# A change to a kernel

A Trainium2 kernel in raw Bass. Each change is traced through the code before it is run; then its result is given, and at the end why.

## The inputs

From the reference program:

~~~python
kernel_name = 'mk_gnn_preln_d4_gnn_r32_5a5eee'
~~~

The reference program's inputs, by name, type and shape:

~~~text
x: float32 [50000, 128]
src: int32 [50000]
dst: int32 [50000]
edge_weight: float32 [50000]
L0_gnn_W1: float32 [128, 128]
L0_gnn_b1: float32 [128]
L0_gnn_W2: float32 [128, 128]
L0_gnn_b2: float32 [128]
L1_gnn_W: float32 [128, 256]
L1_gnn_b: float32 [128]
L2_gnn_W_self1: float32 [128, 256]
L2_gnn_W_neigh1: float32 [128, 256]
L2_gnn_b1: float32 [256]
L2_gnn_W_self2: float32 [256, 128]
L2_gnn_W_neigh2: float32 [256, 128]
L2_gnn_b2: float32 [128]
L3_gnn_We1: float32 [257, 128]
L3_gnn_be1: float32 [128]
L3_gnn_We2: float32 [128, 128]
L3_gnn_be2: float32 [128]
L3_gnn_Wu1: float32 [256, 128]
L3_gnn_bu1: float32 [128]
L3_gnn_Wu2: float32 [128, 128]
L3_gnn_bu2: float32 [128]
L3_gnn_gamma: float32 [128]
L3_gnn_beta: float32 [128]
~~~

## The kernel

This version passes the check below. Parts that the changes do not touch are left out, as marked.

~~~python
from contextlib import ExitStack
import concourse.bass as bass
# ... lines 3 to 8 stand in the diff
ds = bass.ds
P = 128
NODES = 50000
EDGES = 50000
BLOCKS = 392
TILES = 392
NP = BLOCKS * P
PAD_NODE = NP - 1
STEPS = TILES + BLOCKS
# ... lines 18 to 20 left out
CH = 4
CHUNKS = TILES // CH
NLOADS = 24
TABW = [512, STEPS - 512, TILES]
Q4 = 4
BC = BLOCKS // Q4
GROUPS = BLOCKS // Q4
TURNS = GROUPS // 2
RING = 32
GC = 4
AGR = 52
W4 = Q4 * P
FULL = NODES // W4
REST = (NODES - FULL * W4) // Q4
EPS = 1e-5
LEADE = 7
assert STEPS % US == 0 and WINS == GROUPS and TILES == GC * GROUPS and FULL == GROUPS - 1 and NODES % Q4 == 0
class Chain:
    def __init__(self, eng, sem):
        self.eng, self.sem, self.done, self.i, self.k, self.per = eng, sem, 0, None, 0, 0
# ... lines 41 to 46 left out
    def mark(self, ins):
        ins.then_inc(self.sem, 1)
        if self.i is None:
            self.done += 1
            return self.done
        self.k += 1
        return self.i, self.per, self.done - self.first * self.per + self.k
    def made(self, less):
        if self.i is None:
            return self.done - less
        return self.i, self.per, self.done - self.first * self.per + self.k - less
    def after(self, mark):
        if not isinstance(mark, int):
            mark = mark[0] * mark[1] + mark[2]
        self.eng.wait_ge(self.sem, mark)
    def link(self, ins):
        self.after(self.mark(ins))
def staggered(eng, parts, chain=None, links=0):
    most = max(lag for lag, _ in parts)
    first = max(1, (most + 3) // 2)
    first += (TURNS - first) % 2
    for n in range(2 * first):
        for lag, do in parts:
            if n >= lag:
                do(*divmod(n - lag, 2))
    with eng.Fori(first, TURNS - 1, 2) as i:
        if chain:
            chain.turn(i, 2 * links, first)
        for b in range(4):
            for lag, do in parts:
                back, parity = divmod(b - lag, 2)
                do(i + back, parity)
        if chain:
            chain.over(TURNS)
    for n in range(GROUPS, GROUPS + most):
        for lag, do in parts:
            if n - lag < GROUPS:
                do(*divmod(n - lag, 2))
def program(nc, a, out):
    with ExitStack() as ctx, ExitStack() as early:
        def sb(name, shape, dt=F32):
            return ctx.enter_context(nc.sbuf_tensor(name, shape, dt))
        def tmp(name, shape, dt=F32):
            return early.enter_context(nc.sbuf_tensor(name, shape, dt))
        def sem(name):
            return ctx.enter_context(nc.semaphore(name))
        def pair(name):
            return [sem(f"{name}{k}") for k in range(2)]
        def dram(name, shape, dt=F32):
            return nc.dram_tensor(name, shape, dt).ap()
# ... lines 97 to 103 stand in the diff
        deg_row = dram("deg_row", [BLOCKS, P])
        steps_d = dram("message_steps", [1, WINS, STEPW], I32)
        def rows(t, g):
            return t[0:(t.shape[0] // W4) * W4, :].rearrange("(g p j) d -> g p (j d)", j=Q4, p=P)[g]
        def node_rows(t, r):
            return t[ds(r, W4), :].rearrange("(p j) d -> p (j d)", j=Q4)
        def q(t):
            return t.rearrange("p (j d) -> p j d", j=Q4)
        def four(t):
            return t[:, :].rearrange("p (o d) -> p o d", o=1).broadcast_to([P, Q4, P])
# ... lines 114 to 119 stand in the diff
        tab_p = sb("tab_p", [1, WINS, STEPW], I32)
        tab_a = sb("tab_a", [1, WINS, 4], I32)
        tab_w = sb("tab_w", [1, GROUPS + 6], I32); tab_s = sb("tab_s", [1, GROUPS], I32); tab_t0 = sb("tab_t0", [1, WINS + 2], I32)
        six = [sb(f"six{k}", [P, 8 * GC], I32) for k in range(2)]
        dix = [sb(f"dix{k}", [P, 8 * GC], I32) for k in range(2)]
        w1 = sb("w1", [P, P]); w2 = sb("w2", [P, P]); wlT = sb("wlT", [P, 2, P])
        w31 = sb("w31", [P, 2, 2 * P])
        ws1, wn1 = w31[:, 0, :], w31[:, 1, :]
        w42 = sb("w42", [P, 2, 2, P])
        we1 = sb("we1", [P, 2, P])
        wu1 = sb("wu1", [P, 2, P]); wu2 = sb("wu2", [P, P])
        b1col = sb("b1col", [P, 2]); bu1col = sb("bu1col", [P, 1])
        b1bc = sb("b1bc", [P, P]); we1c = sb("we1c", [P, P])
        wm = sb("wm", [P, P]); cm = sb("cm", [1, P])
        b2bc = sb("b2bc", [P, P]); gam = sb("gam", [P, P]); bet = sb("bet", [P, P]); lbbc = sb("lbbc", [P, P])
        sb2bc = sb("sb2bc", [P, P]); be1bc = sb("be1bc", [P, P]); bu2bc = sb("bu2bc", [P, P])
        XB = sb("XB", [P, 2, W4]); Z = sb("Z", [P, 2, W4]); HO = sb("HO", [P, 2, W4]); HT = sb("HT", [P, 2, W4])
        T12 = sb("T12", [P, 2, 2, W4]); T1 = T12[:, :, 0, :]; T2 = T12[:, :, 1, :]; src2T = sb("src2T", [P, TILES], I32)
        MV = sb("MV", [P, 2, Q4, 2]); ST = sb("ST", [P, 2, Q4, 6]); SC = sb("SC", [P, 2, Q4]); BI = sb("BI", [P, 2, Q4]); SD = sb("SD", [P, 2, Q4]); epsc = sb("epsc", [P, 1])
        src_o = tmp("src_o", [P, TILES], I32); dst_o = tmp("dst_o", [P, TILES], I32); ew_o = tmp("ew_o", [P, TILES])
        iota_i = tmp("iota_i", [P, STEPS], I32); iota_h = tmp("iota_h", [P, BLOCKS], F16)
        upper = tmp("upper", [P, P]); upper_h = tmp("upper_h", [P, P], F16)
        lower_h = tmp("lower_h", [P, P], F16); ones_h = tmp("ones_h", [P, P], F16)
        part_i = tmp("part_i", [P, 1], I32); part_f = tmp("part_f", [P, 1])
        cut_i = tmp("cut_i", [P, TILES], I32); cut_j = tmp("cut_j", [P, TILES], I32)
        slo = tmp("slo", [P, TILES]); shi = tmp("shi", [P, TILES])
        dlo = tmp("dlo", [P, TILES]); dhi = tmp("dhi", [P, TILES + 1])
        oh_lo = tmp("oh_lo", [P, 4, P], F16); oh_hi = tmp("oh_hi", [P, 4, BLOCKS], F16)
        sg_lo = tmp("sg_lo", [P, 4, P], F16)
        steps_c = tmp("steps_c", [P, BLOCKS]); steps_d2 = tmp("steps_d2", [P, BLOCKS]); dmat = tmp("dmat", [P, P])
        mvx = tmp("mvx", [P, BLOCKS, 2])
        oh_bk = tmp("oh_bk", [P, 2 * CH, BLOCKS], F16)
        junk = tmp("junk", [P, 2, BLOCKS])
        deg = tmp("deg", [P, BLOCKS]); dego = tmp("dego", [P, BLOCKS]); degr = tmp("degr", [P, BLOCKS]); dclamp = tmp("dclamp", [P, BLOCKS])
        cnt = tmp("cnt", [BC, Q4]); cntk = tmp("cntk", [BC, 1]); big = tmp("big", [BC, 1]); cum = tmp("cum", [BC, Q4]); tile_id = tmp("tile_id", [BC, Q4])
        pair_in = tmp("pair_in", [BC, 2]); rho = tmp("rho", [BC, Q4]); before = tmp("before", [BC, Q4])
        before_i = tmp("before_i", [BC, Q4], I32); first = tmp("first", [BC, Q4]); start = tmp("start", [BC, Q4])
        diag = tmp("diag", [BC, BC, Q4]); diag1 = tmp("diag1", [BC, BC]); blk = tmp("blk", [BC, Q4])
        tri = tmp("tri", [BC, BC]); prec = tmp("prec", [BC, BC]); perm = tmp("perm", [BC, Q4, BLOCKS])
        dT = tmp("dT", [BC, 2, W4]); blkrep = tmp("blkrep", [BC, Q4, P]); nblk = tmp("nblk", [BC, Q4, P])
        dgT = tmp("dgT", [BC, W4])
        ge = tmp("ge", [BC, 512])
        b_row = tmp("b_row", [P, STEPS]); t_bc = tmp("t_bc", [BC, STEPS]); t_cl = tmp("t_cl", [1, STEPS])
        ls_row = tmp("ls_row", [1, TILES]); ls_i = tmp("ls_i", [1, TILES], I32)
        t_i = tmp("t_i", [1, STEPS], I32); b_i = tmp("b_i", [1, STEPS], I32)
        t16 = tmp("t16", [1, WINS], I32); b15_i = tmp("b15_i", [1, STEPS], I32)
        half_i = tmp("half_i", [1, 2 * WINS + 2], I32); bank_i = tmp("bank_i", [1, 2 * WINS + 2], I32); slot_f = tmp("slot_f", [1, 2 * WINS + 2]); wrap = tmp("wrap", [1, 2 * WINS + 2])
        high = tmp("high", [1, 2, WINS], I32)
        m_f = tmp("m_f", [1, STEPS])
        posf = tmp("posf", [P, 2 * CH])
        pos_i = [tmp(f"pos_i{k}", [P, CH], I32) for k in range(2)]
        pack = [tmp(f"pack{k}", [P, CH, 4], I32) for k in range(2)]
        e_in = tmp("e_in", [BC, Q4, P * 4], I32); e_f = tmp("e_f", [BC, P]); e_dst = tmp("e_dst", [BC, Q4, P])
# ... lines 173 to 178 stand in the diff
        early.close()
        AG = sb("AG", [P, (AGR + 1) * W4])
        M = sb("M", [P, RING, P]); OH = sb("OH", [P, 2 * US, P])
        H = sb("H", [P, 2, 2, W4])
        ES = sb("ES", [P, 2, W4])
        RB = [w42[0:1, :, :, :].rearrange("p h k d -> p (h k d)"), w31[0:1, :, :].rearrange("p h d -> p (h d)")]
        banks = ctx.enter_context(nc.psum_tensor("banks", [P, 8 * W4], F32))
        ps = [banks[:, k * W4:(k + 1) * W4] for k in range(8)]
        pt = ps[4]
        lanes_p, b1_p, b2_p, lb_p = (ps[7][:, k * P:(k + 1) * P] for k in range(4))
        s_clamp = sem("degrees_clamped"); s_pow = sem("roots_made"); s_norm = sem("norms_made"); s_sb = sem("sign_biases_made"); s_sg = sem("signs_made"); s_df = sem("steps_differenced"); s_const = sem("consts_made"); s_cv = sem("consts_cast"); s_load = sem("edges_loaded")
        s_pad = sem("padding_set"); s_w = sem("weights_loaded")
        s_oh = sem("hist_onehots"); s_hist = sem("hist_columns")
        s_deg = sem("degrees_read"); s_cnt = sem("block_counts")
        s_cd = sem("count_diag"); s_cr = sem("count_rows"); s_pr = sem("precedence"); s_ro = sem("rank_sums")
        s_pm = sem("permutation"); s_dt = sem("degrees_turned"); s_dd = sem("degrees_turned_read"); s_dp = sem("degrees_permuted")
        s_dg = sem("degree_rank_order"); s_dgt = sem("degree_rows"); s_dgc = sem("degree_rows_read"); s_dr = sem("degree_rows_stored")
        s_tabm = sem("table_products"); s_tabr = sem("table_reads"); s_ge = sem("table_masks")
        s_diag = sem("diag_made"); s_base = sem("rank_bases"); s_rk = sem("rank_onehots")
        s_rank = sem("rank_products"); s_rr = sem("rank_reads"); s_pack = pair("rows_packed")
        s_scat = pair("rows_placed"); s_el = sem("sorted_loaded"); s_ec = sem("sorted_cast")
        s_et = sem("sorted_turned"); s_er = sem("sorted_read"); s_sel = sem("tile_masks"); s_selm = sem("tile_products")
        s_rel = sem("walk_ready"); s_wt = sem("weights_turned"); s_ezero = sem("message_tail_zeroed"); s_tq = sem("message_steps_stored"); s_steps = sem("message_steps_loaded")
        tiles_ready = sem("tiles_ready"); win_done = sem("windows_done"); oh_ready = sem("onehots_ready")
        ev_act = sem("sums_copied"); ev_first = sem("first_sums_copied")
        chunk_in = [sem(f"chunk_gathered{k}") for k in range(RING // GC)]
# ... lines 205 to 210 stand in the diff
        s_row = sem("rows_scaled")
        s_es = sem("edges_summed"); s_gl = sem("messages_made")
        in_ = pair("rows_loaded"); late = pair("late_loaded")
        st = pair("table_stored"); sv = pair("state_stored"); sh = pair("turned_stored")
        est = pair("messages_stored"); etl = pair("messages_loaded")
# ... lines 216 to 223 stand in the diff
            return i * TURN[w][min(d, 6)] + TURNS * sum(TURN[w][:d])
        def need(eng, s, value):
            if not isinstance(value, int) or value > 0:
                eng.wait_ge(s, value)
        def settled(eng, d):
            for what, sems in (("st", st), ("sv", sv), ("sh", sh)):
                for k in range(2):
                    need(eng, sems[k], turns(d + 1, what))
# ... lines 232 to 236 left out
        def held(i, b):
            k = i % (AGR // 2)
            return AG[:, ds(k * (2 * W4) + b * W4, W4)]
        def Z4(i, b):
            k = i % 2
            return H[:, :, :, :].rearrange("p k b d -> p (k b d)")[:, ds(k * (2 * W4) + b * W4, W4)]
        def half_of(d, b, k):
            if d == 4:
                return [ps[7 - 3 * h].rearrange("p (j k d) -> p j k d", j=2, k=2)[:, :, k, :] for h in range(2)]
            return [banks[:, 5 * W4:7 * W4].rearrange("p (j k d) -> p j k d", j=Q4, k=2)[:, :, k, :]]
# ... lines 247 to 254 left out
        def stand(eng):
            eng.sem_inc(paced, 1)
        @block.sync
        def _(sp):
# ... lines 259 to 290 left out
            def rest(d):
                return (a["x"] if d < 6 else out)[FULL * W4:NODES].rearrange("(p j) d -> p (j d)", j=Q4)
# ... lines 293 to 296 left out
            def load0(i, b, free):
# ... lines 298 to 300 left out
                if isinstance(g, int) and g == FULL:
                    sp.dma_start(XB[0:REST, b, :], rest(0)).then_inc(in_[b], 16)
                    return
                sp.dma_start(XB[:, b, :], rows(a["x"], g)).then_inc(in_[b], 16)
            def store0(i, b):
                sp.wait_ge(s_t1, 2 * i + b + 1)
                stand(sp)
                sp.dma_start(rows(tabs[0], 2 * i + b), T1[:, b, :]).then_inc(st[b], 16)
# ... lines 309 to 314 left out
            for k in range(2):
                sp.wait_ge(s_scat[k], 16 * TILES // 2)
# ... lines 317 to 322 left out
            def placed(d, table, buf, ready, done):
                def do(i, b):
                    g = 2 * i + b
                    sp.wait_ge(ready[0], g + (at(d, ready[1]) + 1))
                    stand(sp)
                    sp.dma_start(node_rows(table, spot(g, FULL)), buf[:, b, :]).then_inc(done[b], 16)
                return do
            def whole_rows(d, table, buf, ready, done):
                def do(i, b):
                    g = 2 * i + b
                    sp.wait_ge(ready[0], g + (at(d, ready[1]) + 1))
                    stand(sp)
                    sp.dma_start(table[g], Z4(i, b) if buf is H else buf[:, b, :]).then_inc(done[b], 16)
                return do
            def loaded(d, table, buf, free, done):
                def do(i, b):
                    g = 2 * i + b
                    need(sp, free[0], g + (at(d, free[1]) - 1))
                    stand(sp)
                    sp.dma_start(buf[:, b, :] if len(buf.shape) == 3 else buf[:, b, 0, :], table[g]).then_inc(done[b], 16)
                return do
# ... lines 344 to 359 stand in the diff
            def placed5(i, b):
                g = 2 * i + b
                sp.wait_ge(s_t1, g + (at(5, "t1") + 1))
                stand(sp)
                sp.wait_ge(s_t2, g + (at(5, "t2") + 1))
                stand(sp)
                sp.dma_start(node_rows(pairs.rearrange("(n k) d -> n (k d)", k=2), spot(g, FULL)), both(b)).then_inc(st[b], 16)
            kept(3, "sv", sv)
            kept(3, "sh", sh)
            staggered(sp, [(0, loaded(4, h3_d, Z, (s_mma, "mma"), in_)), (0, loaded(4, states[3], XB, (s_t2, "t2"), late)),
                           (2, whole_rows(4, states[4], T2, (s_t2, "t2"), sv)), (2, placed(4, tabs[0], T1, (s_t1, "t1"), st))])
            kept(4, "sv", sv)
            staggered(sp, [(0, loaded(5, states[4], XB, (s_row, "row"), in_)), (1, whole_rows(5, states[5], H, (s_var, "var"), sv)),
                           (3, placed5)])
            kept(5, "sv", sv)
            kept(5, "sh", sh)
# ... lines 376 to 379 left out
            def store_edges(i, b):
                c = 2 * i + b
                sp.wait_ge(s_gl, c + 1)
                stand(sp)
                sp.dma_start(e_d.rearrange("(c t p) d -> c p t d", t=GC, p=P)[c], q(ES[:, b, :])).then_inc(est[b], 16)
            def load_edges(i, b):
                w = 2 * i + b
                for k in range(2):
                    if isinstance(w, int):
# ... lines 389 to 396 left out
            def late6(i, b):
# ... lines 398 to 400 left out
                sp.dma_start(XB[:, b, :], states[5][g]).then_inc(late[b], 16)
# ... lines 402 to 407 left out
            def store6(i, b):
# ... lines 409 to 411 left out
                if isinstance(g, int) and g == FULL:
                    sp.dma_start(rest(6), T2[0:REST, b, :]).then_inc(st[b], 16)
                    return
                sp.dma_start(node_rows(out, spot(g, FULL - 1)), T2[:, b, :]).then_inc(st[b], 16)
            staggered(sp, [(LEADE + 3, load6), (0, store_edges), (5, load_edges), (LEADE + 5, late6), (LEADE + 7, store6)])
            for k in range(2):
                sp.wait_ge(st[k], turns(7, "st"))
        @block.gpsimd
        def _(pool):
# ... lines 421 to 451 left out
            def lists(turn, h, both):
                col = turn * (16 * GC) + h * (8 * GC)
# ... lines 454 to 458 left out
            def phase(ph, table):
                for k in range(2):
                    pool.wait_ge(st[k], turns(ph + 1, "st"))
# ... lines 462 to 522 left out
        def _(act):
# ... lines 524 to 546 left out
            def deviations(d, free):
                def do(i, b):
# ... lines 549 to 552 left out
                    nc.scalar.activation(SD[:, b, :], MV[:, b, :, 1], ACT.Sqrt, bias=epsc[:, 0:1]).then_inc(s_sd, 1)
# ... lines 554 to 567 left out
            def turned_stored(d, table):
                def do(i, b):
# ... lines 570 to 572 left out
                    act.dma_start(table[g], HT[:, b, :]).then_inc(sh[b], 16)
                return do
            def product(d):
                def do(i, b):
                    g = 2 * i + b
                    act.wait_ge(s_mm, g + (at(d, "mm") + 1))
# ... lines 579 to 583 left out
                    last.then_inc(s_t1, 1)
                return do
            def sums(ph):
                def do(i, b):
# ... lines 588 to 595 left out
                    copy(AG[:, ds(spot[2], W4)], banks[:, ds(spot[0], W4)]).then_inc(ev_first, 1)
                    copy(AG[:, ds(spot[3], W4)], banks[:, ds(spot[1], W4)]).then_inc(ev_act, 1)
                return do
            def signs(i, b):
                g = 2 * i + b
                for c in range(CH):
                    col = g * CH + c
# ... lines 603 to 605 left out
                    nc.scalar.activation(sg_hi[:, c, :], iota_f[:, 0:BLOCKS], ACT.Sign, bias=shi[:, ds(col, 1)]).then_inc(s_sg, 1)
# ... lines 607 to 611 left out
            nc.scalar.activation(sdx[:, :], mvx[:, :, 1], ACT.Sqrt, bias=epsc[:, 0:1]).then_inc(s_pow, 1)
            act.wait_ge(s_norm, 1)
            def rows0(i, b):
# ... lines 615 to 617 left out
                if isinstance(g, int) and g == FULL:
                    act.dma_start(XB[0:REST, b, :], a["x"][FULL * W4:NODES].rearrange("(p j) d -> p (j d)", j=Q4)).then_inc(in_[b], 16)
                    return
                act.dma_start(XB[:, b, :], rows(a["x"], g)).then_inc(in_[b], 16)
# ... lines 622 to 630 left out
            def hidden4(i, b):
# ... lines 632 to 636 left out
                nc.scalar.activation(H[:, b, 1, :], ps[6], ACT.Relu, bias=b1col[:, 1:2]).then_inc(s_hid, 1)
# ... lines 638 to 646 left out
            def hidden6(i, b):
# ... lines 648 to 651 left out
                nc.scalar.activation(H[:, b, 1, :], ps[5], ACT.Gelu, bias=bu1col[:, 0:1]).then_inc(s_hid, 1)
            def copied6(i, b):
# ... lines 654 to 658 left out
                copy(T1[:, b, :], held(i, b)).then_inc(s_pre, 1)
# ... lines 660 to 662 left out
        def _(pe):
            mm = nc.tensor.matmul
# ... lines 665 to 671 left out
            mm(ps[7][0:1, P:2 * P], be2col[:, :], wu1[:, 1, :], start=True, stop=True).then_inc(s_wt, 1)
            for k in range(2):
                mm(ps[k][:, 0:BLOCKS], zero_h[:, 0:P], oh_bk[:, 0, :], start=True, stop=False, skip_group_check=True)
            def counted(i, b):
                g = 2 * i + b
                for c in range(CH):
# ... lines 678 to 680 left out
                    mm(ps[0][:, 0:BLOCKS], sg_lo[:, c, :], sg_hi[:, c, :], start=False, stop=False, skip_group_check=True).then_inc(s_hist, 1)
# ... lines 682 to 684 left out
            mm(ps[5][:, 0:BLOCKS], dmat[:, :], steps_c[:, :], start=True, stop=True).then_inc(s_df, 1)
# ... lines 686 to 698 left out
            mm(ps[3][0:BC, 0:BC], ones[0:BC, 0:BC], diag1[:, :], start=True, stop=True).then_inc(s_cr, 1)
            pe.wait_ge(s_pr, 1)
            mm(ps[2][0:BC, 8:10], prec[:, :], pair_in[:, :], start=True, stop=True).then_inc(s_ro, 1)
# ... lines 702 to 717 left out
            def ranked(i, b):
                g = 2 * i + b
                for k in range(CH):
# ... lines 721 to 724 left out
                    mm(bank, ones_h[:, :], oh_bk[:, (c - 1) % (2 * CH), :], start=False, stop=False, skip_group_check=True)
                    mm(bank, lower_h[:, :], oh_bk[:, (c - 2) % (2 * CH), :], start=False, stop=False, skip_group_check=True)
                    mm(bank, upper_h[:, :], oh_bk[:, c, :], start=False, stop=False, skip_group_check=True).then_inc(s_rank, 1)
            def turn_rows(d, src_):
                def do(i, b):
# ... lines 730 to 735 left out
                    if d == 4:
                        need(pe, s_t1, g + (at(4, "t1") - 2))
                        need(pe, s_t2, g + (at(4, "t2") - 2))
# ... lines 739 to 742 left out
            def products(d, w):
                def do(i, b):
                    g = 2 * i + b
                    pe.wait_ge(s_ht, g + (at(d, "ht") + 1))
                    need(pe, s_t1, g + at(d, "t1") - (1 if d < 2 else 0))
                    if d in (2, 5):
                        need(pe, s_t2, g + at(d, "t2"))
                    for j in range(Q4):
                        lhs = q(HT[:, b, :])[:, j, :]
                        if d < 2:
# ... lines 753 to 759 stand in the diff
            pe.wait_ge(s_t1, GROUPS)
            n = 0
            for kind in range(3):
                w = TABW[kind]
                if kind >= 2:
                    pe.wait_ge(s_tabr, kind - 1)
                for c in range(Q4):
                    pe.wait_ge(s_ge, n + 1)
                    n += 1
                    mm(ps[6 + kind % 2][:, 0:w], ones[0:BC, :], ge[:, 0:w], start=(c == 0), stop=(c == Q4 - 1)).then_inc(s_tabm, 1)
# ... lines 770 to 774 left out
            for c in range(Q4):
                pe.wait_ge(s_sel, 2 * c + 1)
                for h, (lo, hi) in enumerate(((0, 512), (512, STEPS))):
                    last = mm(ps[2 + h][:, 0:hi - lo], e_dst[:, c, :], sel[:, 0, lo:hi], start=(c == 0), stop=False)
                last.then_inc(s_selm, 1)
                pe.wait_ge(s_sel, 2 * c + 2)
                for h, (lo, hi) in enumerate(((0, 512), (512, STEPS))):
                    last = mm(ps[2 + h][:, 0:hi - lo], nblk[:, c, :], sel[:, 1, lo:hi], start=False, stop=(c == Q4 - 1))
                last.then_inc(s_selm, 1)
            pe.wait_ge(s_rel, 1)
            def walk(ph):
# ... lines 786 to 792 left out
                def do(i, b):
# ... lines 794 to 803 left out
                    if ph < 5:
                        pe.wait_ge(tiles_ready, ((v[15] >> 16) & 511) + (TILES * ph + 1))
# ... lines 806 to 820 left out
            def hidden4(i, b):
                g = 2 * i + b
                pe.wait_ge(s_ht, g + (at(4, "ht") + 1))
                pe.wait_ge(in_[b], turns(4, "in", i) + 16)
# ... lines 825 to 829 left out
            def out4(i, b):
                g = 2 * i + b
                pe.wait_ge(s_hid, g + (at(4, "hid") + 1))
                pe.wait_ge(s_ht, g + (at(4, "ht") + 3) if not isinstance(g, int) else at(4, "ht") + min(g + 3, GROUPS))
                need(pe, s_t1, g + at(4, "t1"))
                need(pe, s_t2, g + at(4, "t2"))
                for j in range(Q4):
                    half = ps[7 - 3 * (j // 2)][:, (j % 2) * 2 * P:(j % 2 + 1) * 2 * P]
# ... lines 838 to 842 left out
            def hidden6(i, b):
                g = 2 * i + b
                pe.wait_ge(s_ht, g + (at(6, "ht") + 1))
                pe.wait_ge(in_[b], turns(6, "in", i) + 32)
# ... lines 847 to 852 left out
                mm(ps[5], cm[:, :], RB[b], start=False, stop=True).then_inc(s_mma, 1)
# ... lines 854 to 861 left out
        def _(dve):
            v = nc.vector
            chain = Chain(dve, link_v)
# ... lines 865 to 876 left out
            v.tensor_tensor(lower_h[:], ones_h[:], upper_h[:], ALU.subtract).then_inc(s_cv, 1)
            dve.wait_ge(s_cv, 3)
            dve.wait_ge(s_load, 96)
            for t, lo, hi in ((src_o, slo, shi), (dst_o, dlo, dhi)):
# ... lines 881 to 883 left out
                v.tensor_copy(hi[:, 0:TILES], cut_i[:])
# ... lines 885 to 888 left out
            v.tensor_scalar(slo[:], slo[:], -1.0, 0.5, ALU.mult, ALU.add)
            link(v.tensor_scalar(shi[:], shi[:], -1.0, 0.5, ALU.mult, ALU.add))
            dve.sem_inc(s_sb, 1)
            dve.wait_ge(s_w, 16 * (NLOADS - 1))
            dve.sem_inc(s_cv, 1)
            dve.wait_ge(s_wt, 1)
            v.tensor_copy(wlT[:, 0, :], ps[6][:, P:2 * P])
            v.tensor_copy(wlT[:, 1, :], ps[6][:, 0:P])
            v.tensor_copy(we2T[:, :], ps[6][:, 2 * P:3 * P]).then_inc(s_wt, 1)
# ... lines 898 to 903 stand in the diff
                    last = v.bn_stats(ST[:, b, j, :], q(src_)[:, j, :])
                link(last)
                stand(dve)
                for j in range(Q4):
                    last = v.bn_aggr(MV[:, b, j, :] if into is None else into[j], ST[:, b, j, :])
                return last
            def hist(i, b):
                g = 2 * i + b
                for c in range(CH):
                    col = g * CH + c
                    need(dve, s_hist, col - 3)
                    v.tensor_scalar(oh_lo[:, c, :], iota_h[:, 0:P], dlo[:, ds(col, 1)], None, ALU.is_equal)
                    v.tensor_scalar(oh_hi[:, c, :], iota_h[:, :], dhi[:, ds(col, 1)], None, ALU.is_equal).then_inc(s_oh, 1)
            def pre0(i, b):
                g = 2 * i + b
                dve.wait_ge(in_[b], i * 16 + 16)
                link(spread(0, b, XB[:, b, :]))
                v.tensor_copy(mvx[:, ds(g * Q4, Q4), :], MV[:, b, :, :]).then_inc(s_var, 1)
            staggered(dve, [(0, hist), (1, pre0)], chain, 2)
            dve.wait_ge(s_hist, TILES)
# ... lines 924 to 927 left out
            for k in range(Q4):
                v.tensor_scalar(tile_id[:, k:k + 1], part_f[0:BC, :], float(k * BC), None, ALU.add)
                v.tensor_scalar(blk[:, k:k + 1], part_f[0:BC, :], float(Q4), float(k), ALU.mult, ALU.add)
            link(v.tensor_scalar(big[:, :], part_f[0:BC, :], float(1 - FULL), 0.0, ALU.add, ALU.max))
            link(v.tensor_scalar(big[:, :], big[:, :], float(1 << 20), None, ALU.mult))
# ... lines 933 to 944 left out
            v.tensor_scalar(diag1[:, :], ident[0:BC, 0:BC], cntk[:, :], None, ALU.mult).then_inc(s_cd, 1)
# ... lines 946 to 956 left out
            v.scalar_tensor_tensor(prec[:, :], crow, cntk[:, :], tri[:, :], ALU.is_gt, ALU.add).then_inc(s_pr, 1)
# ... lines 958 to 978 left out
            v.tensor_scalar(ndr[:, :], degr[:, :], 1.0, None, ALU.max).then_inc(s_clamp, 1)
# ... lines 980 to 983 left out
            def rank_onehot(col, c):
                v.tensor_scalar(oh_bk[:, c % (2 * CH), :], iota_h[:, :], dhi[:, ds(col, 1)], None, ALU.is_equal).then_inc(s_rk, 1)
# ... lines 986 to 996 left out
            def rank(i, b):
                g = 2 * i + b
                for k in range(CH):
# ... lines 1000 to 1002 left out
                    v.tensor_tensor_reduce(junk[:, c % 2, :], ps[4 + c % 2][:, 0:BLOCKS], oh_bk[:, c, :], 1.0, 0.0,
                                           ALU.mult, ALU.add, posf[:, c:c + 1]).then_inc(s_rr, 1)
# ... lines 1005 to 1012 left out
            for kind in range(3):
                lo = 512 * kind if kind < 2 else 0
                for c in range(Q4):
# ... lines 1016 to 1018 left out
                    col = (first if kind == 2 else start)[:, c:c + 1]
                    v.tensor_scalar(ge[:, 0:TABW[kind]], iota_f[0:BC, lo:lo + TABW[kind]], col, None, ALU.is_ge).then_inc(s_ge, 1)
# ... lines 1021 to 1024 left out
                else:
                    ins = v.scalar_tensor_tensor(ls_row[:, :], got[0:1, 0:TILES], -1.0, iota_f[0:1, 0:TILES], ALU.add, ALU.add)
# ... lines 1027 to 1066 left out
            v.tensor_scalar(tab_a[:, :, 2:4], slot_f[:, 2:2 * WINS + 2].rearrange("o (w k) -> o w k", k=2), float(W4), None, ALU.mult)
            dve.wait_ge(s_el, 64)
            for n in range(3 * Q4):
                k, c = divmod(n, Q4)
                part = slice(c * BC, (c + 1) * BC)
# ... lines 1072 to 1079 left out
                if k == 0:
                    v.tensor_scalar(src2T[:, part], got, 2.0, None, ALU.mult)
                v.tensor_copy((srcT, dstT, ewT)[k][:, part], got).then_inc(s_er, 1)
# ... lines 1083 to 1085 left out
                v.tensor_scalar(sel[:, 0, :], t_bc[:, :], tile_id[:, c:c + 1], None, ALU.is_equal).then_inc(s_sel, 1)
                if c:
                    dve.wait_ge(s_selm, 2 * c)
                v.tensor_scalar(sel[:, 1, :], b_row[0:BC, :], rho[:, c:c + 1], None, ALU.is_equal).then_inc(s_sel, 1)
            dve.wait_ge(s_selm, 2 * Q4)
            link(v.tensor_copy(dstrel[:, 0:512], ps[2][:, 0:512]))
            link(v.tensor_copy(dstrel[:, 512:STEPS], ps[3][:, 0:STEPS - 512]))
            dve.wait_ge(s_dr, 16)
# ... lines 1094 to 1099 stand in the diff
                link(last)
            def onehots(ph):
                def do(i, b):
                    w = 2 * i + b
                    need(dve, win_done, w + (WINS * ph - 1))
                    lanes = (lanes_p if ph in (0, 1, 2, 4) else lane[:, :]).rearrange("p (o d) -> p o d", o=1).broadcast_to([P, US, P])
                    ids = dstrel[:, ds(w * US, US)].rearrange("p (s o) -> p s o", o=1).broadcast_to([P, US, P])
                    v.tensor_tensor(OH[:, b * US:(b + 1) * US, :], lanes, ids, ALU.is_equal).then_inc(oh_ready, 1)
                return do
            def summed(ph, g):
                full_ = min(g + 2, WINS) if isinstance(g, int) else g + 2
                dve.wait_ge(ev_act, full_ + WINS * ph)
            def scaled(i, b, col, other, into):
                g = 2 * i + b
                sums_at = held(i, b)
                for j in range(Q4):
                    last = v.scalar_tensor_tensor(q(into)[:, j, :], q(sums_at)[:, j, :], col[:, ds(g * Q4 + j, 1)],
                                                  other(j), ALU.mult, ALU.add)
                return last
            def pre1(i, b):
                g = 2 * i + b
                summed(0, g)
                need(dve, s_ho, g + (at(1, "ho") - 1))
# ... lines 1123 to 1137 stand in the diff
                    dve.wait_ge(s_sd, g + (at(d, "sd") + 1))
                    need(dve, s_ho, g + (at(d, "ho") - 1))
                    marks["roots"] = chain.mark(v.reciprocal(SC[:, b, :], SD[:, b, :]))
# ... lines 1141 to 1156 stand in the diff
                    scaled(i, b, col, lambda j: q(XB[:, b, :])[:, j, :], Z4(i, b)).then_inc(s_row, 1)
                def stats(i, b):
                    dve.wait_ge(s_row, 2 * i + b + (at(d, "row") + 1))
                    stand(dve)
                    for j in range(Q4):
                        last = v.bn_stats(ST[:, b, j, :], q(Z4(i, b))[:, j, :])
                    marks["stats"] = chain.mark(last)
                def variances(i, b):
                    chain.after(marks["stats"])
                    stand(dve)
# ... lines 1167 to 1173 stand in the diff
                    dve.wait_ge(s_t1, g + (at(d, "t1") + 1))
                    need(dve, done[b], turns(d, what, i))
                    for part, bank, more in zip(parts_of(d, b, 1), half_of(d, b, 1), other(i, b)):
                        last = v.tensor_tensor(part, bank, more, ALU.add)
# ... lines 1178 to 1189 stand in the diff
                summed(3, g)
                need(dve, s_tr, g + (at(4, "tr") - 1))
                by_row = rdr[:, ds(g * Q4, Q4)].rearrange("p (j o) -> p j o", o=1).broadcast_to([P, Q4, P])
                v.tensor_tensor(q(HO[:, b, :]), q(held(i, b)), by_row, ALU.mult).then_inc(s_pre, 1)
            def based4(i, b):
                dve.wait_ge(late[b], turns(4, "late", i) + 16)
                link(v.tensor_tensor(q(XB[:, b, :]), q(XB[:, b, :]), four(sb2bc), ALU.add))
# ... lines 1197 to 1203 stand in the diff
            def edges6(i, b):
                c = 2 * i + b
                dve.wait_ge(tiles_ready, c * GC + (TILES * 5 + GC))
                need(dve, est[b], i * 16)
                for j in range(GC):
                    last = v.scalar_tensor_tensor(q(ES[:, b, :])[:, j, :], we1c[:, :], ewT[:, ds(c * GC + j, 1)],
                                                  M[:, b * GC + j, :], ALU.mult, ALU.add)
                link(last)
                v.tensor_tensor(q(ES[:, b, :]), q(ES[:, b, :]), M[:, (2 + b) * GC:(3 + b) * GC, :], ALU.add).then_inc(s_es, 1)
            def updated(i, b):
                g = 2 * i + b
                dve.wait_ge(s_mm, g + (at(6, "mm") + 1))
                link(v.tensor_tensor(q(Z[:, b, :]), q(ps[6 + b]), four(bu2bc), ALU.add))
                spread(6, b, Z[:, b, :]).then_inc(s_var, 1)
            def final(i, b):
# ... lines 1219 to 1221 left out
                dve.wait_ge(late[b], turns(6, "late", i) + 16)
                for j in range(Q4):
                    v.tensor_tensor(q(XB[:, b, :])[:, j, :], q(XB[:, b, :])[:, j, :], bet[:, :], ALU.add)
                need(dve, st[b], turns(6, "st", i))
                stand(dve)
                for j in range(Q4):
                    last = v.scalar_tensor_tensor(q(T2[:, b, :])[:, j, :], q(Z[:, b, :])[:, j, :], MV[:, b, j, 0:1], gam[:, :], ALU.subtract, ALU.mult)
                link(last)
                for j in range(Q4):
                    last = v.scalar_tensor_tensor(q(T2[:, b, :])[:, j, :], q(T2[:, b, :])[:, j, :], SC[:, b, j:j + 1], q(XB[:, b, :])[:, j, :], ALU.mult, ALU.add)
# ... lines 1232 to 1252 left out
~~~

## The check

Each version is built for the chip and then run in the instruction-level simulator with its race detector on. The run must end, and the outputs must be finite and agree with the reference within bounds. A version can fail by a data race, a semaphore race, a deadlock, NaN or inf, wrong values, a read of memory that it has not written, or a refusal by the build. The simulator fills memory that was never written with NaN and refuses most reads of bytes that still belong to an earlier tile. The race detector takes semaphore waits and drains, with what follows from them, as order. Queue order serves between TensorE's matmuls and transposes, except in the row-tile case below; on another engine it does not order a compute instruction's write after an earlier compute instruction's read, whatever the distance. It also counts as data races, when nothing orders them, two engines on one PSUM bank and 32-partition quadrant, reads included; two matmuls from different row tiles of one tiling mode into one bank and quadrant; and two Pool instructions in which different Q7 cores both read or both write the same 16 partitions, the cores being counted from each operand's start partition. A wait on an engine's compute instruction covers its earlier compute instructions. Most reads of SBUF or PSUM bytes last written under another tensor's name are refused, padding included.

## Change 1, to the kernel above

~~~diff
--- before.py
+++ after.py
@@ -3,6 +3,7 @@
 from concourse import mybir
 F32 = mybir.dt.float32
 F16 = mybir.dt.float16
+BF16 = mybir.dt.bfloat16
 I32 = mybir.dt.int32
 ALU = mybir.AluOpType
 ACT = mybir.ActivationFunctionType
@@ -97,7 +98,7 @@
         edges = dram("edges_by_block", [NP, 4], I32)
         tabs = [dram("table_a", [NP, P]), dram("table_b", [NP, P])]
         pairs = dram("table_pairs", [2 * NP, P])
-        states = {d: dram(f"state{d}", [GROUPS, P, W4]) for d in (2, 3, 4, 5)}
+        states = {d: dram(f"state{d}", [GROUPS, P, W4]) for d in (1, 2, 3, 4, 5)}
         h3_d = dram("h3_turned", [GROUPS, P, W4])
         h5_d = dram("h5_turned", [GROUPS, P, W4])
         e_d = dram("messages", [(TILES + US) * P, P])
@@ -114,6 +115,7 @@
         ident = sb("ident", [P, P])
         lane = sb("lane", [P, P])
         zero_h = sb("zero_h", [P, P], F16)
+        lb3 = sb("lb3", [3 * 32, P], BF16); ones3 = sb("ones3", [3 * 32, P], BF16)
         srcT = sb("srcT", [P, TILES], I32); dstT = sb("dstT", [P, TILES], I32); ewT = sb("ewT", [P, TILES])
         dstrel = sb("dstrel", [P, STEPS])
         nsr = sb("nsr", [P, BLOCKS]); ndr = sb("ndr", [P, BLOCKS]); rdr = sb("rdr", [P, BLOCKS])
@@ -173,6 +175,7 @@
         sel = tmp("sel", [BC, 2, STEPS])
         wl = tmp("wl", [P, 2 * P]); we2 = tmp("we2", [P, P]); we2T = tmp("we2T", [P, P]); be2col = tmp("be2col", [P, 1])
         ones = tmp("ones", [P, P]); zero = tmp("zero", [P, P])
+        lb_rest = tmp("lb_rest", [P, P]); lb_part = tmp("lb_part", [P, 3, P], BF16)
         iota_f = tmp("iota_f", [P, STEPS]); nsrc = tmp("nsrc", [P, BLOCKS]); tab_q = tmp("tab_q", [1, WINS, STEPW], I32)
         sg_hi = oh_bk[:, CH:2 * CH, :]
         sdx, scx, bix = steps_d2, steps_c, dclamp
@@ -205,6 +208,7 @@
         idx_own = sem("indices_copied")
         paced = sem("paced")
         link_v = sem("vector_link")
+        s_x1 = sem("x_biased")
         s_var = sem("variances_made"); s_sd = sem("deviations_made"); s_pre = sem("rows_prepared"); s_ho = sem("rows_normed"); s_tr = sem("rows_turned"); s_ht = sem("turned_copied")
         s_mm = sem("products_made"); s_t1 = sem("table_copied"); s_t2 = sem("state_added")
         s_mma = sem("hidden_products"); s_hid = sem("hidden_made"); s_fin = sem("output_made")
@@ -216,8 +220,8 @@
         ONE = {"pre": [0] + [1] * 6, "var": [1, 0, 1, 1, 0, 1, 1], "sd": [0, 0, 1, 1, 0, 1, 1], "ho": [1, 1, 1, 1, 0, 1, 0], "tr": [1] * 7, "ht": [1] * 7,
                "mm": [1, 1, 1, 0, 1, 1, 1], "t1": [1, 1, 1, 0, 1, 1, 0], "t2": [0, 0, 1, 0, 1, 1, 0],
                "row": [0, 0, 1, 1, 0, 1, 0], "mma": [0, 0, 0, 0, 1, 0, 1], "hid": [0, 0, 0, 0, 1, 0, 1]}
-        TURN = {"in": [32, 0, 16, 16, 16, 16, 32], "late": [0, 0, 0, 0, 16, 0, 16], "st": [16] * 7,
-                "sv": [0, 0, 16, 16, 16, 16, 0], "sh": [0, 0, 0, 16, 0, 16, 0]}
+        TURN = {"in": [32, 16, 16, 16, 16, 16, 32], "late": [0, 0, 0, 0, 16, 0, 16], "st": [16] * 7,
+                "sv": [0, 16, 16, 16, 16, 16, 0], "sh": [0, 0, 0, 16, 0, 16, 0]}
         def at(d, w):
             return GROUPS * sum(ONE[w][:d])
         def turns(d, w, i=0):
@@ -344,16 +348,21 @@
             def kept(d, what, sems):
                 for k in range(2):
                     sp.wait_ge(sems[k], turns(d + 1, what))
-            staggered(sp, [(0, placed(1, tabs[1], T1, (s_t1, "t1"), st))])
-            def load2(i, b):
-                g = 2 * i + b
-                need(sp, s_row, g + (at(2, "row") - 1))
+            def load1(i, b):
+                g = 2 * i + b
+                need(sp, s_x1, g - 1)
                 stand(sp)
                 if isinstance(g, int) and g == FULL:
-                    sp.dma_start(XB[0:REST, b, :], rest(2)).then_inc(in_[b], 16)
+                    sp.dma_start(XB[0:REST, b, :], rest(1)).then_inc(in_[b], 16)
                     return
                 sp.dma_start(XB[:, b, :], node_rows(a["x"], spot(g, FULL - 1))).then_inc(in_[b], 16)
-            staggered(sp, [(1, load2), (5, placed(2, tabs[0], T1, (s_t1, "t1"), st)), (5, whole_rows(2, states[2], T2, (s_t2, "t2"), sv))])
+            def store1(i, b):
+                sp.wait_ge(s_x1, 2 * i + b + 1)
+                stand(sp)
+                sp.dma_start(states[1][2 * i + b], T2[:, b, :]).then_inc(sv[b], 16)
+            staggered(sp, [(1, load1), (3, store1), (5, placed(1, tabs[1], T1, (s_t1, "t1"), st))])
+            kept(1, "sv", sv)
+            staggered(sp, [(1, loaded(2, states[1], XB, (s_row, "row"), in_)), (5, placed(2, tabs[0], T1, (s_t1, "t1"), st)), (5, whole_rows(2, states[2], T2, (s_t2, "t2"), sv))])
             kept(2, "sv", sv)
             staggered(sp, [(3, placed(3, tabs[1], HO, (s_ho, "ho"), st)), (0, loaded(3, states[2], XB, (s_row, "row"), in_)),
                            (2, whole_rows(3, states[3], H, (s_var, "var"), sv))])
@@ -753,7 +762,9 @@
                             last = mm(q(ps[6 + b] if d == 0 else ps[5 + b])[:, j, :], lhs, w, start=True, stop=True)
                         else:
                             half = ps[5 + j // 2][:, (j % 2) * 2 * P:(j % 2 + 1) * 2 * P]
-                            last = mm(half, lhs, w, start=True, stop=True)
+                            last = mm(half, lhs, w, start=True, stop=(d != 2), skip_group_check=(d == 2))
+                            if d == 2:
+                                last = mm(half[:, P:2 * P], ones3[:, :], lb3[:, :], start=False, stop=True, skip_group_check=True)
                     last.then_inc(s_mm, 1)
                 return do
             staggered(pe, [(0, ranked), (2, products(0, w1[:, :])), (1, turn_rows(0, HO))])
@@ -898,6 +909,14 @@
             dve.wait_ge(s_wt, 3)
             v.tensor_copy(wm[:, :], ps[7][:, 0:P])
             v.tensor_copy(cm[:, :], ps[7][0:1, P:2 * P])
+            v.memset(lb3[:, :], 0.0)
+            v.memset(ones3[:, :], 1.0)
+            link(v.tensor_copy(lb_rest[:, :], lbbc[:, :]))
+            for k in range(3):
+                link(v.tensor_copy(lb_part[:, k, :], lb_rest[:, :]))
+                v.tensor_copy(lb3[k * 32:k * 32 + 1, :], lb_part[k * 32:k * 32 + 1, k, :])
+                if k < 2:
+                    link(v.tensor_tensor(lb_rest[:, :], lb_rest[:, :], lb_part[:, k, :], ALU.subtract))
             link(v.tensor_copy(lane[:, :], iota_f[:, 0:P]))
             def spread(d, b, src_, into=None):
                 for j in range(Q4):
@@ -1094,6 +1113,11 @@
             link(v.memset(dstrel[:, STEPS - 1:STEPS], -1.0))
             dve.sem_inc(s_rel, 1)
             dve.wait_ge(s_tq, 17)
+            def biased1(i, b):
+                dve.wait_ge(in_[b], turns(1, "in", i) + 16)
+                need(dve, sv[b], turns(1, "sv", i))
+                stand(dve)
+                v.tensor_tensor(q(T2[:, b, :]), q(XB[:, b, :]), four(b2bc), ALU.add).then_inc(s_x1, 1)
             def constants():
                 for row, what in ((lanes_p, lane), (b1_p, b1bc), (b2_p, b2bc), (lb_p, lbbc)):
                     last = v.tensor_copy(row, what[:, :])
@@ -1123,15 +1147,15 @@
                 scaled(i, b, ndr, lambda j: b1_p, Z[:, b, :]).then_inc(s_pre, 1)
             settled(dve, 0)
             constants()
-            node, part = (XB[:, k, 0:TILES].bitcast(I32) for k in range(2))
+            node, part = (T2[:, k, 0:TILES].bitcast(I32) for k in range(2))
             v.tensor_scalar(node, dstT[:, :], P - 1, 2, ALU.bitwise_and, ALU.logical_shift_left)
             link(v.tensor_scalar(part, dstT[:, :], 7, Q4 - 1, ALU.logical_shift_right, ALU.bitwise_and))
             link(v.tensor_tensor(node, node, part, ALU.bitwise_or))
             link(v.tensor_scalar(part, dstT[:, :], 9, 9, ALU.logical_shift_right, ALU.logical_shift_left))
             link(v.tensor_tensor(node, node, part, ALU.bitwise_or))
-            v.tensor_scalar(dstT[:, :], node, 2.0, 1.0, ALU.mult, ALU.add)
-            staggered(dve, [(0, onehots(0)), (2, pre1)])
-            def walked(d, col, bias):
+            link(v.tensor_scalar(dstT[:, :], node, 2.0, 1.0, ALU.mult, ALU.add))
+            staggered(dve, [(0, onehots(0)), (2, pre1), (2, biased1)])
+            def walked(d, col):
                 marks = {}
                 def roots(i, b):
                     g = 2 * i + b
@@ -1141,16 +1165,10 @@
                 def offsets(i, b):
                     chain.after(marks["roots"])
                     v.scalar_tensor_tensor(BI[:, b, :], MV[:, b, :, 0], -1.0, SC[:, b, :], ALU.mult, ALU.mult).then_inc(s_pre, 1)
-                def biased(i, b):
-                    dve.wait_ge(in_[b], turns(d, "in", i) + TURN["in"][d])
-                    marks["biased"] = chain.mark(v.tensor_tensor(q(XB[:, b, :]), q(XB[:, b, :]), four(bias), ALU.add))
                 def summed_rows(i, b):
                     g = 2 * i + b
                     summed(d - 1, g)
-                    if bias is None:
-                        dve.wait_ge(in_[b], turns(d, "in", i) + TURN["in"][d])
-                    else:
-                        chain.after(chain.made(0 if isinstance(g, int) else 1))
+                    dve.wait_ge(in_[b], turns(d, "in", i) + TURN["in"][d])
                     need(dve, s_ho, g + (at(d, "ho") - 3))
                     if d in (3, 5):
                         need(dve, sv[b], turns(d, "sv", i) - TURN["sv"][d])
@@ -1167,7 +1185,7 @@
                     for j in range(Q4):
                         last = v.bn_aggr(MV[:, b, j, :], ST[:, b, j, :])
                     last.then_inc(s_var, 1)
-                return roots, offsets, biased, summed_rows, stats, variances
+                return roots, offsets, summed_rows, stats, variances
             def added(d, other, done, what):
                 def do(i, b):
                     g = 2 * i + b
@@ -1178,12 +1196,12 @@
                     last.then_inc(s_t2, 1)
                 return do
             settled(dve, 1)
-            roots, offsets, biased, summed_rows, stats, variances = walked(2, ndr, b2_p)
-            staggered(dve, [(5, roots), (5, offsets), (4, summed_rows), (4, stats), (4, variances), (0, onehots(1)), (3, biased),
-                            (6, added(2, lambda i, b: [q(Z4(i, b))], sv, "sv"))], chain, 3)
+            roots, offsets, summed_rows, stats, variances = walked(2, ndr)
+            staggered(dve, [(5, roots), (5, offsets), (4, summed_rows), (4, stats), (4, variances), (0, onehots(1)),
+                            (6, added(2, lambda i, b: [q(Z4(i, b))], sv, "sv"))], chain, 2)
             settled(dve, 2)
-            roots, offsets, biased, summed_rows, stats, variances = walked(3, rdr, lb_p)
-            staggered(dve, [(4, summed_rows), (4, stats), (4, variances), (0, onehots(2)), (3, biased), (4, roots), (4, offsets)], chain, 3)
+            roots, offsets, summed_rows, stats, variances = walked(3, rdr)
+            staggered(dve, [(4, summed_rows), (4, stats), (4, variances), (0, onehots(2)), (4, roots), (4, offsets)], chain, 2)
             settled(dve, 3)
             def pre4(i, b):
                 g = 2 * i + b
@@ -1197,7 +1215,7 @@
             staggered(dve, [(0, onehots(3)), (5, added(4, lambda i, b: [q(XB[:, b, :])[:, 2 * h:2 * h + 2, :] for h in range(2)], sv, "sv")), (1, pre4), (3, based4)], chain, 1)
             settled(dve, 4)
             constants()
-            roots, offsets, biased, summed_rows, stats, variances = walked(5, rdr, None)
+            roots, offsets, summed_rows, stats, variances = walked(5, rdr)
             staggered(dve, [(5, roots), (5, offsets), (4, summed_rows), (4, stats), (4, variances), (0, onehots(4)),
                             (6, added(5, lambda i, b: [four(be1bc)], st, "st"))], chain, 2)
             settled(dve, 5)
~~~

### Trace

1. Hunks, in the diff's order.
 - BF16 name; `states` gains key 1, a DRAM tensor.
 - `lb3`, `ones3` [96,128] bf16 persistent; `lb_rest`, `lb_part` early temporaries.
 - Semaphore `s_x1`; `TURN["in"][1]` and `TURN["sv"][1]` become 16.
 - SP: `load2` becomes `load1` in pass 1, `store1` is new, and pass 2 loads `states[1]`.
 - PE: for d == 2 a second matmul adds `lb3` into columns P:2P of each half (banks 5, 6).
 - DVE setup splits `lbbc` into three bf16 parts.
 - DVE `biased1` writes T2 in pass 1; `node`/`part` move from XB to T2; `biased` leaves `walked`; links go from 3 to 2.

2. Algebra. Before, pass 2 loaded x and added `b2_p`; pass 3 loaded `states[2]` and added `lb_p`. Now pass 1 forms x + b2 into `states[1]`. The second halves (`half_of(d, b, 1)`, index k=1) feed `added(2)`, whose T2 is stored as `states[2]`. For j the half is `ps[5 + j // 2][:, (j % 2)*256 : ...]`, and its P:2P is exactly k=1. The bias therefore lands on the value that pass 3 reads. Nothing is dropped or doubled.

3. Accumulation bits. j=0: `start=True` on bank 5 columns 0:256 clears the bank's bits, writes, and sets 0:256. The bias matmul with `start=False` hits 128:256, where the bits are set, and adds. j=1: `start=True` clears the bank's bits again and writes 256:512; its bias adds on 384:512. j=0's finished data stays, because the Trainium skill on PSUM says only bits are cleared. j=2,3 repeat on bank 6. No group is resumed after another's start. d=5 keeps `stop=True`. K=96 from partition 0 and K=128 both begin at row 0, so no different row tile is addressed. Both operands are bf16 in SBUF, N=128, M=128: legal.

4. Value of the bias. `ones3` is all 1.0; `lb3` is zero except rows 0, 32, 64, which receive parts 0, 1, 2. Three bf16 parts carry about 24 bits. Chain order: the memsets come before `link(v.tensor_copy(lb_rest...` and that wait covers them. Each `lb_part` copy is linked before `lb3` reads it; the subtract is linked for k=0,1; the final copy is covered by `link(v.tensor_copy(lane...`. Start partitions 0, 32, 64 match between input and output. PE's pass-2 reads come after many waits on later DVE increments such as `s_rel`.

5. Is `lbbc` loaded by then? The block follows `dve.wait_ge(s_w, 16 * (NLOADS - 1))`. The load list is left out, so whether `lbbc` is among those 23 cannot be read; no printed line shows otherwise.

6. Space. After `early.close()`: AG 53·2048 = 108544, M 16384, OH 8192 (US=8 from 784/98), H 8192, ES 4096: 145408. Kept tensors: XB, Z, HO, HT 16384; T12 8192; src2T, srcT, dstT, ewT 6272; dstrel 3136; nsr, ndr, rdr 4704; ident, lane, zero_h 1280; weights from w1 to wu2 8704 (w1, w2, wlT 2048; w31, w42 4096; we1, wu1, wu2 2560); b1bc through bu2bc, with wm and cm, 5632 (eleven rows of 512); tab_a, tab_w, tab_s, tab_t0 2776; six and dix 512; small ones about 300. That is about 57892. tab_p is 392·STEPW; `v[15]` asks for at least 16, giving 6272. Sum about 209572, plus 512 new: 210084, against about 208 KiB. It fits at STEPW 16; STEPW itself is left out. The early temporaries come to about 130 KB, under the 145408 that replaces them.

7. XB in pass 1. Do the first loads overwrite XB while something reads it? `need(sp, s_x1, g - 1)` is skipped for g=0,1. SP has by then passed `store0`'s waits up to `s_t1` 98, and pass 0's table rows derive from XB reads. The other former user, `node`/`part`, would have raced, but now uses T2. g=2 waits for `s_x1` ≥ 1, meaning group 0's bias is done; g=50 waits for 49, covering group 48. Last: g=97 is reached at n=98 in the static tail, with XB[0:84] from `rest(1)`. Partitions 84..127 hold group 95's finite data. With lag 1 the loop's largest g is 96 = FULL-1, so the clamp holds.

8. T2 in pass 1. `node` and `part` are finished by `link(v.tensor_scalar(dstT...` before any `biased1`. `need(dve, sv[b], turns(1, "sv", i))` is 16·i: at i=0 nothing, at i=1 the first store on that buffer. T2 and T1 are distinct column ranges of T12, so the T1 stores do not touch it. Pass 2's `added` writes T2 only after `settled(dve, 1)`, which includes `sv` = 784.

9. Counts. `in_[b]`: pass 0 gives 49·32 = 1568; `biased1` waits 1568 + 16i + 16, and `load1` supplies 49 per buffer, ending at 2352. Pass 2 waits 2352 + 16i + 16, which `loaded(2)` supplies. A later load cannot meet an earlier wait, because it is gated by `s_x1` or, across passes, by `store1` at 98. `sv`: 49 stores by `store1`, `kept(1)` waits 784, then `loaded(2)` reads `states[1]`. Its `s_row` g-1 protects XB.

10. Deadlock. `placed(1)` at lag 5 now stands behind `load1(G+4)` and `store1(G+2)`, both needing `biased1(G+2)`, behind `pre1(G+2)`, which needs window G+3's sums and row G's `s_ho`. ACT's `product(G+2)` needs T1 freed by `placed(G)`. Could ACT block on that before window G+3's sums? `product(p)` waits `s_mm` for p, which needs `pre1(p)`, hence `summed(0, p)` with window p+1. With p = G+2 that is window G+3 already copied, and row p already normed. ACT's lags are left out, yet any order that runs already satisfies this. PE `products(p)` needs `product(p-2)`, hence `placed(p-4)`, hence window p-1, which its own input already required. `biased1(g)` also needs `store1(g-2)`, issued at n=g+1, behind `load1(g)`, which needs only `biased1(g-2)`. The ring closes without a cycle.

11. Removed `biased`. Its `in_` wait moves into `summed_rows` unconditionally, so XB is read after its load, and no DVE write of XB remains to link. Chain marks per group in passes 2 and 3 are `roots` and `stats`: two, matching `chain, 2`, as pass 5 uses. All three `walked` callers unpack five names, matching the return. `b2_p` and `lb_p` are still written, only unused.

12. Weighing. No fault is met on the printed lines. Unseen are the `lbbc` load order, STEPW and the ACT lags. The riskiest new access is the `load1` DMA into XB at the pass boundary, closed by the moved `node, part = (T2[...` and by SP's `s_t1` waits; next is the `start=False` bias, closed by its issue directly after its own start. The forecast is a pass.

Verdict before the run: it passes the check (chance of passing: 82 in 100).

### Result

The version passed the check.

## Why change 1 passed

A near version deadlocked:

~~~text
DeadlockException: Deadlock detected!
simulate(): machine quiescent with 5 timeline(s) still parked — deadlock:
  Core 0: ACT waits for DVE, DVE waits for SP, SP waits for ACT.
  The program has branches, so an instruction said to be still to come may never run.
  Core 0: ACT is stuck at I-8519 (EventSemaphore, just before kernel.py:551): rows_prepared (Sem169) is 1 and must be >= 2. DVE I-26251 (TensorScalarPtr, kernel.py:1139) would add 1, but comes 7 instructions after I-26242, where DVE is stuck; 82 more instructions would add to it.
[cut]
~~~

From that version to this one:

~~~diff
--- before.py
+++ after.py
@@ -351,5 +351,5 @@
             def load1(i, b):
                 g = 2 * i + b
-                need(sp, sv[b], turns(1, "sv", i))
+                need(sp, s_x1, g - 1)
                 stand(sp)
                 if isinstance(g, int) and g == FULL:
@@ -360,6 +360,6 @@
                 sp.wait_ge(s_x1, 2 * i + b + 1)
                 stand(sp)
-                sp.dma_start(states[1][2 * i + b], XB[:, b, :]).then_inc(sv[b], 16)
-            staggered(sp, [(0, placed(1, tabs[1], T1, (s_t1, "t1"), st)), (3, store1), (1, load1)])
+                sp.dma_start(states[1][2 * i + b], T2[:, b, :]).then_inc(sv[b], 16)
+            staggered(sp, [(1, load1), (3, store1), (5, placed(1, tabs[1], T1, (s_t1, "t1"), st))])
             kept(1, "sv", sv)
             staggered(sp, [(1, loaded(2, states[1], XB, (s_row, "row"), in_)), (5, placed(2, tabs[0], T1, (s_t1, "t1"), st)), (5, whole_rows(2, states[2], T2, (s_t2, "t2"), sv))])
@@ -1116,6 +1116,7 @@
             def biased1(i, b):
                 dve.wait_ge(in_[b], turns(1, "in", i) + 16)
+                need(dve, sv[b], turns(1, "sv", i))
                 stand(dve)
-                v.tensor_tensor(q(XB[:, b, :]), q(XB[:, b, :]), four(b2bc), ALU.add).then_inc(s_x1, 1)
+                v.tensor_tensor(q(T2[:, b, :]), q(XB[:, b, :]), four(b2bc), ALU.add).then_inc(s_x1, 1)
             def constants():
                 for row, what in ((lanes_p, lane), (b1_p, b1bc), (b2_p, b2bc), (lb_p, lbbc)):
@@ -1153,5 +1154,5 @@
             link(v.tensor_scalar(part, dstT[:, :], 9, 9, ALU.logical_shift_right, ALU.logical_shift_left))
             link(v.tensor_tensor(node, node, part, ALU.bitwise_or))
-            v.tensor_scalar(dstT[:, :], node, 2.0, 1.0, ALU.mult, ALU.add)
+            link(v.tensor_scalar(dstT[:, :], node, 2.0, 1.0, ALU.mult, ALU.add))
             staggered(dve, [(0, onehots(0)), (2, pre1), (2, biased1)])
             def walked(d, col):
~~~

It could most easily have broken in SP's queue in pass 1. `biased1(g)` waits for `load1(g)`, and on DVE it stands before `pre1(g+1)`. That row feeds ACT, PE and ACT's `product`, which raises `s_t1`, and `placed` waits on it. In `staggered(sp, [(1, load1), (3, store1), (5, placed(1, ...))])` the trip n issues `load1(n-1)` first and `placed(n-5)` last. So `placed(0)` comes at n=5, after `load1(4)` and `store1(2)`, and no early load is held behind a table row.

The near version lists `placed` first at lag 0. SP then meets `placed(0)` at n=0 and `placed(1)` at n=1, both before `load1(0)`. DVE stands in `biased1(0)` at its `in_` wait, the only wait between `pre1(0)` and `pre1(1)` that SP serves. `pre1(0)` has raised `rows_prepared` to 1, and ACT needs 2, which `pre1(1)` behind it on DVE would give. The message's ring, ACT to DVE to SP to ACT, is this one. Which `placed` held SP is not printed.

The rule comes from the code: each engine's waits hold what follows in its own queue, so a load must not stand behind a wait that depends on that load. The message shows the ring closing.

On a chip. No chip run of this version is shown, and a pass in the simulator leaves that open.

The trace in hindsight. The forecast was right. Step 10 decided it: it put `placed(G)` behind `load1(G+4)` and `store1(G+2)` and found no cycle, which recounts correctly. It closed ACT's part with "any order that runs already satisfies this", an inference from the waits and not a trace of ACT's queue, since ACT's lags are left out. Step 12 ranked the XB boundary as riskiest, while the near version broke at the SP order.

Steps 5 and 6 rest on left-out lines (the load list, `STEPW`, `US`). Recounted: the small tensors are 368 bytes rather than about 300, so step 6's 210084 becomes 210152, still under about 208 KiB. The pass settles the doubt over space, and in the simulator those over `lbbc` loading and ACT's order.

To carry over. When a new load is put on a queue that also stores results, run the first trips and check that no store wait ahead of the load depends, through the other engines' program order, on that same load.
